# A change to a kernel

A Trainium2 kernel in raw Bass. Each change is traced through the code before it is run; then its result is given, and at the end why.

## The inputs

From the reference program:

~~~python
kernel_name = 'mk_flamingo_gated_d1_seqx_r4_667d55'
~~~

The reference program's inputs, by name, type and shape:

~~~text
x: float32 [8, 112, 256]
ctx_1024: float32 [8, 375, 256]
g_xattn: float32 [1]
g_ffn: float32 [1]
L0_xattn_Wq: float32 [256, 256]
L0_xattn_bq: float32 [256]
L0_xattn_Wk: float32 [256, 256]
L0_xattn_bk: float32 [256]
L0_xattn_Wv: float32 [256, 256]
L0_xattn_bv: float32 [256]
L0_xattn_Wo: float32 [256, 256]
L0_xattn_bo: float32 [256]
L0_ffn_gate_w: float32 [256, 8]
L0_ffn_gate_b: float32 [8]
L0_ffn_sw1: float32 [1, 256, 512]
L0_ffn_sb1: float32 [1, 512]
L0_ffn_sw2: float32 [1, 256, 256]
L0_ffn_sb2: float32 [1, 256]
L0_ffn_rw1: float32 [8, 256, 512]
L0_ffn_rb1: float32 [8, 512]
L0_ffn_rw2: float32 [8, 256, 256]
L0_ffn_rb2: float32 [8, 256]
~~~

## The kernel

This version passes the check below. Parts that the changes do not touch are left out, as marked.

~~~python
from contextlib import ExitStack
import concourse.bass as bass
from concourse import mybir
BF16 = mybir.dt.bfloat16
I32 = mybir.dt.int32
U32 = mybir.dt.uint32
F32 = mybir.dt.float32
F32R = mybir.dt.float32r
ALU = mybir.AluOpType
ACT = mybir.ActivationFunctionType
AX = mybir.AxisListType
B, S, D = 8, 112, 256
HEADS, HD = 16, 16
KC = D // 128
TOK = B * S
HALF = TOK // 2
G = 4
NG = HEADS // G
E = 9
ER = 8
F = 256
PIECES = 3
PW = 512
EPS = 1e-5
NEG = -1e30
LEAST = -3e38
PART = 128
TOP = 2
NT = TOP * TOK // PART + ER - 1
XG = 4
NV = 4
def block_kernel(nc, x, ctxT, wqT, wkT, wvT, woT, bqk, bvo, gates, gate_w, gate_b, w_all, b_routed,
                 b1_shared, b2_shared, out):
    with ExitStack() as ctx:
        def sb(name, shape, dt=F32, scope=ctx):
            return scope.enter_context(nc.sbuf_tensor(name, shape, dt))
        def sem(name):
            return ctx.enter_context(nc.semaphore(name))
        x_sb = sb("x_sb", [S, B, D])
        w_hi = sb("w_hi", [128, E * PIECES * PW], F32R)
        w_lo = sb("w_lo", [128, E * PIECES * PW], F32R)
        ident = sb("ident", [128, 128])
        ones_r = sb("ones_r", [128, 128], F32R)
        gate_cols = sb("gate_cols", [128, 2])
        tanh_gate = sb("tanh_gate", [128, 2])
        stats = sb("stats", [S, B, 6])
        meanvar = sb("meanvar", [S, B, 2])
        std = sb("std", [S, B])
        rstd = sb("rstd", [S, B])
        att = ctx.enter_context(ExitStack())
        ctxT_sb = sb("ctxT_sb", [128, KC, TOK], scope=att)
        xhatT = sb("xhatT", [128, KC, TOK], scope=att)
        wq_sb = sb("wq_sb", [128, KC, D], scope=att)
        wk_sb = sb("wk_sb", [128, KC, D], scope=att)
        wv_sb = sb("wv_sb", [128, KC, D], scope=att)
        wo_sb = sb("wo_sb", [128, KC, D], scope=att)
        bqk_sb = sb("bqk_sb", [128, 2, KC], scope=att)
        bvo_sb = sb("bvo_sb", [S, 2, D], scope=att)
        qT = sb("qT", [128, KC, TOK], scope=att)
        kT = sb("kT", [128, KC, TOK], scope=att)
        v_sb = sb("v_sb", [S, B, D], scope=att)
        mask = sb("mask", [S, S], scope=att)
        q_now = sb("q_now", [128, KC, S], scope=att)
        k_diag = sb("k_diag", [128, NG, G, 2, S], scope=att)
        v_pad = sb("v_pad", [S, HEADS // 2, 2, 2, HD], scope=att)
        raw = sb("raw", [128, PIECES, PW], scope=att)
        sc_sb = sb("sc_sb", [S, 2, G, S], scope=att)
        rowmax = sb("rowmax", [S, 2, G], scope=att)
        pT_sb = sb("pT_sb", [S, 2, G, S], scope=att)
        sums = sb("sums", [S, HEADS], scope=att)
        rsum = sb("rsum", [S, HEADS], scope=att)
        rexp = sb("rexp", [S, HEADS, HD], scope=att)
        rT_sb = sb("rT_sb", [128, KC, S], scope=att)
        oT_sb = sb("oT_sb", [128, KC, S], scope=att)
        y_sb = sb("y_sb", [S, D], scope=att)
        early = att.enter_context(ExitStack())
        xhat = sb("xhat", [S, B, D], scope=early)
        early.close()
        probs = sb("probs", [S, NG, G, S], scope=att)
        att.close()
        x2n_all = sb("x2n", [128, B * D])
        x2n = x2n_all[0:S, :].rearrange("p (b d) -> p b d", b=B)
        gw_sb = sb("gw_sb", [128, KC, ER])
        gb_sb = sb("gb_sb", [S, ER])
        b1s = sb("b1s", [128, 2 * KC])
        b1s_half = sb("b1s_half", [128, KC])
        b2s = sb("b2s", [S, D])
        bias = sb("bias", [128, 2 * F + D], F32R)
        pg = sb("pg", [S, B, ER])
        pg2 = sb("pg2", [S, B, ER])
# ... lines 91 to 93 left out
        first = sb("first", [S, B])
        hot = sb("hot", [S, TOP, B, ER])
        both = sb("both", [S, 2 * B, ER], BF16)
        iota8 = sb("iota8", [S, B, ER])
        before = sb("before", [S, S], BF16)
        ones_b = sb("ones_b", [S, 128], BF16)
        iota_j = sb("iota_j", [128, ER, 7])
# ... lines 101 to 162 left out
        x_rows = nc.dram_tensor("x_rows", [TOK, D], F32, kind="Internal").ap()
        y_rows = nc.dram_tensor("y_rows", [TOP * TOK + NT * PART, D], F32, kind="Internal").ap()
        bank = [ctx.enter_context(nc.psum_tensor(f"bank{n}", [128, 512], F32)) for n in range(8)]
        def grid(t, p, n, w):
            return t[0:p, 0:n * w].rearrange("p (n w) -> p n w", n=n)
# ... lines 168 to 180 left out
        s_wk, s_wv, s_wq, s_small, s_b, s_wo = (
            sem(n) for n in ("wk_in", "wv_in", "wq_in", "small_in", "biases_in", "wo_in"))
# ... lines 183 to 185 left out
        s_const, s_zero = sem("consts_ready"), sem("zeros_ready")
        s_k, s_kt = sem("k_projected"), sem("kT_ready")
        s_v, s_vs = sem("v_projected"), sem("v_ready")
        s_st2 = sem("meanvars_ready")
        s_st, s_stats, s_std, s_rstd, s_xh = (
            sem("stats_ready"), sem("meanvar_ready"), sem("std_ready"), sem("rstd_ready"), sem("xhat_ready"))
        s_xt, s_xts = sem("xhat_transposed"), sem("xhatT_ready")
        s_q, s_qt = sem("q_projected"), sem("qT_ready")
# ... lines 194 to 196 left out
        s_kd = [sem(f"k_diag_in{g}") for g in range(NG)]
        s_sc, s_mk, s_sh, s_ex, s_sum = (
            sem("scores_ready"), sem("scores_masked"), sem("scores_shifted"),
            sem("probs_ready"), sem("sums_ready"))
# ... lines 201 to 229 left out
        s_fin, s_out = sem("out_ready"), sem("out_stored")
        block = ctx.enter_context(nc.Block())
        def head_rows(h):
            return slice(HD * (h % 8), HD * (h % 8) + HD)
        @block.sync
        def _(sp):
            for n in range(2):
                sp.dma_start(x_sb[:, n * B // 2:(n + 1) * B // 2, :], x[:, n * B // 2:(n + 1) * B // 2, :])\
                    .then_inc(s_x[n], 16)
            sp.dma_start(bqk_sb[:, :, :], bqk).then_inc(s_small, 16)
            sp.dma_start(bvo_sb[:, :, :], bvo.partition_broadcast(S)).then_inc(s_small, 16)
            sp.dma_start(gate_cols[:, :], gates.partition_broadcast(128)).then_inc(s_small, 16)
            sp.dma_start(wv_sb[:, :, :], wvT).then_inc(s_wv, 16)
            sp.dma_start(wq_sb[:, :, :], wqT).then_inc(s_wq, 16)
            sp.dma_start(wo_sb[:, :, :], woT).then_inc(s_wo, 16)
            for j in range(PIECES):
                sp.dma_start(raw[:, j, :], w_all[j]).then_inc(s_raw[j], 16)
            def load_keys(p, g):
                for h in range(G * g, G * g + G):
                    sp.dma_start(k_diag[head_rows(h), g, h % G, :, :],
                                 kT[head_rows(h), h // 8, bass.ds(p * (2 * S), 2 * S)]).then_inc(s_kd[g], 16)
            sp.wait_ge(s_zero, 1)
            sp.wait_ge(s_kt, 2 * KC)
            for g in range(NG):
                load_keys(0, g)
            def load_weights(e, j):
                sp.wait_ge(s_wlo, PIECES * (e - 1) + j + 1)
                sp.dma_start(raw[:, j, :], w_all[bass.ds(PIECES * e + j, 1)].rearrange("a p n -> (a p) n"))\
                    .then_inc(s_raw[j], 16)
            with sp.Fori(0, B // 2 - 1) as p:
                for j in range(PIECES):
                    load_weights(2 * p + 1, j)
                for g in range(NG):
                    sp.wait_ge(s_sc, NG * (2 * p + 1) + g + 1)
                    load_keys(p + 1, g)
                    if g:
                        load_weights(2 * p + 2, g - 1)
            for e in (B - 1, B):
                for j in range(PIECES):
                    load_weights(e, j)
            sp.wait_ge(s_x2, B)
            sp.wait_ge(s_wlo, PIECES * E)
            sp.dma_start(gw_sb[:, :, :], gate_w).then_inc(s_gl, 16)
            sp.dma_start(gb_sb[:, :], gate_b.partition_broadcast(S)).then_inc(s_gl, 16)
            sp.dma_start(b_raw[:, :], b_routed).then_inc(s_b, 16)
            sp.dma_start(b1s[:, :], b1_shared).then_inc(s_b, 16)
            sp.dma_start(b2s[:, :], b2_shared.partition_broadcast(S)).then_inc(s_b, 16)
            for n in range(2):
                half = slice(n * B // 2, (n + 1) * B // 2)
                sp.wait_ge(s_xh, B + (n + 1) * B // 2)
                sp.dma_start(x_rows.rearrange("(b s) d -> s b d", s=S)[:, half, :], x2n[:, half, :])\
                    .then_inc(s_xr, 16)
            sp.wait_ge(s_brow, 2)
            sp.wait_ge(s_fc, 1)
            sp.dma_start(bias[0:ER, :].bitcast(F32), b_hi[:, :].bitcast(F32)).then_inc(s_bias, 16)
            sp.dma_start(bias[ER:2 * ER, :].bitcast(F32), b_lo[:, :].bitcast(F32)).then_inc(s_bias, 16)
            for n in range(2):
                sp.wait_ge(s_yw[n], 16 * ((NT + 1 - n) // 2))
            for b in range(B):
                sp.dma_start(y_back[:, :, b, :],
                             y_rows[0:TOP * TOK, :].rearrange("(k b s) d -> s k b d", k=TOP, s=S)[:, :, b, :])\
                    .then_inc(s_yback[b], 16)
            for b in range(B):
# ... lines 293 to 296 left out
        def _(pool):
            nc.gpsimd.memset(ident[:, :], 0.0).then_inc(s_const, 1)
            nc.gpsimd.memset(mask[:, :], 0.0).then_inc(s_const, 1)
            pool.wait_ge(s_const, 2)
            nc.gpsimd.affine_select(out=ident[:, :], in_=ident[:, :], compare_op=ALU.not_equal, fill=1.0,
                                    base=0, pattern=[[-1, 128]], channel_multiplier=1).then_inc(s_const, 1)
            nc.gpsimd.affine_select(out=mask[:, :], in_=mask[:, :], compare_op=ALU.is_ge, fill=NEG,
                                    base=0, pattern=[[-1, S]], channel_multiplier=1).then_inc(s_const, 1)
            nc.gpsimd.memset(k_diag[:, :, :, :, :], 0.0).then_inc(s_zero, 1)
            nc.gpsimd.memset(v_pad[:, :, :, :, :], 0.0).then_inc(s_const, 1)
            nc.gpsimd.memset(ones_r[:, :].bitcast(F32), 1.0).then_inc(s_const, 1)
            def split(e, j):
                    at = bass.ds(PW * (PIECES * e + j), PW)
                    pool.wait_ge(s_whi, PIECES * e + j + 1)
                    nc.gpsimd.tensor_tensor(w_lo[:, at], raw[:, j, :], w_hi[:, at], ALU.subtract)\
                        .then_inc(s_wlo, 1)
            def shift(b, g):
                pool.wait_ge(s_mk, NG * b + g + 1)
                nc.gpsimd.tensor_tensor(sc_sb[:, g % 2, :, :], sc_sb[:, g % 2, :, :],
                                        rowmax[:, g % 2, :].unsqueeze(2).to_broadcast([S, G, S]), ALU.subtract)\
                    .then_inc(s_sh, 1)
            with pool.Fori(0, B) as b:
                for g in range(NG):
                    shift(b, g)
                    if g:
                        split(b, g - 1)
            for j in range(PIECES):
                split(E - 1, j)
            pool.wait_ge(s_wlo, PIECES * E)
            pool.wait_ge(s_x2, B)
            nc.gpsimd.memset(bias[:, :].bitcast(F32), 0.0).then_inc(s_fc, 1)
            small = dict(allow_small_or_imprecise_dtypes=True)
            nc.gpsimd.iota(iota8[:, :, :], pattern=[[0, B], [1, ER]], base=0, channel_multiplier=0, **small)
# ... lines 330 to 333 left out
            nc.gpsimd.iota(row8[:, :], pattern=[[0, 1]], base=0, channel_multiplier=1, **small).then_inc(s_fc, 1)
            nc.gpsimd.iota(dump[:, :], pattern=[[-PART, NT]], base=-TOP * TOK, channel_multiplier=-1, **small)
            nc.gpsimd.iota(vals[:, :, 1], pattern=[[S, TOP * B]], base=0, channel_multiplier=1, **small)
            nc.gpsimd.memset(vals[:, :, 0], 1.0)
# ... lines 338 to 362 left out
            def gather(t):
                if t >= XG:
                    pool.wait_ge(s_xtp, t - XG + 1)
                nc.gpsimd.indirect_dma_start(
                    xg[:, t % XG, :], None, x_rows, bass.IndirectOffsetOnAxis(ap=tok_i[:, t:t + 1], axis=0),
                    bounds_check=TOK - 1).then_inc(s_xg[t % XG], 16)
            def scatter(t):
                pool.wait_ge(s_yo, t + 1)
                nc.gpsimd.indirect_dma_start(
                    y_rows, bass.IndirectOffsetOnAxis(ap=row_i[:, t:t + 1], axis=0), ye[:, t % 2, :], None,
                    bounds_check=TOP * TOK + NT * PART - 1).then_inc(s_yw[t % 2], 16)
            pool.wait_ge(s_idx, 1)
            pool.wait_ge(s_xr, 32)
            pool.wait_ge(s_us, 8)
            for t in range(NT + XG + 1):
                if t < NT:
                    gather(t)
                if t > XG:
                    scatter(t - XG - 1)
        @block.tensor
        def _(pe):
            def project(ps, w, rhs, m, n):
                for k in range(KC):
                    last = nc.tensor.matmul(ps[:, 0:HALF], w[:, k, m * 128:(m + 1) * 128],
                                            rhs[:, k, n * HALF:(n + 1) * HALF], start=(k == 0), stop=(k == KC - 1))
                return last
            pe.wait_ge(s_wk, 16)
            for n in range(2):
                pe.wait_ge(s_ctx[n], 16)
                for m in range(KC):
                    project(bank[2 * n + m], wk_sb, ctxT_sb, m, n).then_inc(s_k, 1)
            def values(p):
                if p >= 2:
                    pe.wait_ge(s_vs, p - 1)
                for b in (2 * p, 2 * p + 1):
                    for k in range(KC):
                        mm = nc.tensor.matmul(bank[6 + p % 2][0:S, (b % 2) * D:(b % 2 + 1) * D],
                                              ctxT_sb[:, k, b * S:(b + 1) * S], wv_sb[:, k, :],
                                              start=(k == 0), stop=(k == KC - 1))
                mm.then_inc(s_v, 1)
            pe.wait_ge(s_wv, 16)
            values(0)
            values(1)
            pe.wait_ge(s_const, 3)
            for n in range(2):
                for b in range(4 * n, 4 * n + 4):
                    pe.wait_ge(s_xh, b + 1)
                    for k in range(KC):
                        t = 2 * n + k
                        if b == 4 * n:
                            pe.wait_ge(s_kt, t + 1)
                        mm = nc.tensor.transpose(bank[t][:, (b % 4) * S:(b % 4 + 1) * S],
                                                 xhat[:, b, k * 128:(k + 1) * 128], ident[0:S, 0:S])
                mm.then_inc(s_xt, 1)
            pe.wait_ge(s_wq, 16)
            for n in range(2):
                pe.wait_ge(s_xts, KC * (n + 1))
                for m in range(KC):
                    if n:
                        pe.wait_ge(s_qt, m + 1)
                    project(bank[4 + m], wq_sb, xhatT, m, n).then_inc(s_q, 1)
            values(2)
            values(3)
            def scores(b, g, first):
                if g % 2 == 0:
                    pe.wait_ge(s_qn[g // 2], b + 1)
                pe.wait_ge(s_kd[g], 16 * G * (b // 2 + 1))
                if not (first and g < 2):
                    pe.wait_ge(s_mk, NG * b + g - 1)
                nc.tensor.matmul(sc_ps[g % 2], q_now[:, g // 2, :],
                                 k_diag[:, g, :, bass.ds(b % 2, 1), :].rearrange("p h o s -> p h (o s)"),
                                 start=True, stop=True).then_inc(s_sc, 1)
            def turn(b, g, first):
                pe.wait_ge(s_ex, NG * b + g + 1)
                if not (first and g < 2):
                    pe.wait_ge(s_pts, NG * b + g - 1)
                for h in range(G):
                    mm = nc.tensor.transpose(pT_ps[g % 2][:, h, :], probs[:, g, h, :], ident[0:S, 0:S])
                mm.then_inc(s_pt, 1)
            def pv(b, g, first):
                pe.wait_ge(s_pts, NG * b + g + 1)
                if g == 0:
                    pe.wait_ge(s_vp, b + 1)
                    if not first:
                        pe.wait_ge(s_on, b)
                for h in range(G):
                    pair = 2 * g + h // 2
                    at = 32 * (pair % 4)
                    mm = nc.tensor.matmul(oT_ps[at:at + 32, g // 2, :],
                                          v_pad[:, pair, h % 2, :, :].rearrange("p a d -> p (a d)"),
                                          pT_sb[:, g % 2, h, :], start=(h % 2 == 0), stop=(h % 2 == 1))
                mm.then_inc(s_pv, 1)
            def turn_rsum(b, first):
                pe.wait_ge(s_re, b + 1)
                if not first:
                    pe.wait_ge(s_rts, b)
                for k in range(KC):
                    mm = nc.tensor.transpose(rT_ps[:, k, :],
                                             rexp[:, 8 * k:8 * k + 8, :].rearrange("p a d -> p (a d)"),
                                             ident[0:S, 0:S])
                mm.then_inc(s_rt, 1)
            def out_proj(b, first):
                pe.wait_ge(s_on, b + 1)
                if first:
                    pe.wait_ge(s_wo, 16)
                    pe.wait_ge(s_vs, B // 2)
                else:
                    pe.wait_ge(s_yb, b)
                for k in range(KC):
                    mm = nc.tensor.matmul(y_ps, oT_sb[:, k, :], wo_sb[:, k, :], start=(k == 0), stop=(k == KC - 1))
                mm.then_inc(s_y, 1)
            def attend(i, now=True, before=True, last=True, first=False, second=False, third=False):
                for g in range(NG):
                    if now:
                        scores(i, g, first)
                    if last and g == 1:
                        out_proj(i - 2, third)
                    if before:
                        turn(i - 1, g, second)
                        if g:
                            pv(i - 1, g - 1, second)
                if before:
                    turn_rsum(i - 1, second)
                    pv(i - 1, NG - 1, second)
            attend(0, before=False, last=False, first=True)
            attend(1, last=False, second=True)
            attend(2, third=True)
            with pe.Fori(3, B) as i:
                attend(i)
            attend(B, now=False)
            out_proj(B - 1, False)
            for n in range(2):
                for b in range(4 * n, 4 * n + 4):
                    pe.wait_ge(s_xh, B + b + 1)
                    for k in range(KC):
                        mm = nc.tensor.transpose(bank[2 * n + k][:, (b % 4) * S:(b % 4 + 1) * S],
                                                 x2n[:, b, k * 128:(k + 1) * 128], ident[0:S, 0:S])
                mm.then_inc(s_x2t, 1)
            pe.wait_ge(s_gl, 32)
            for b in range(B):
                pe.wait_ge(s_x2t32, KC * (b // 4 + 1))
                for k in range(KC):
                    mm = nc.tensor.matmul(lg_ps[:, b, :], x2T[:, k, b * S:(b + 1) * S], gw_sb[:, k, :],
                                          start=(k == 0), stop=(k == KC - 1))
            mm.then_inc(s_lg, 1)
            SHARED = (E - 1) * PIECES * PW
            def shared_up(n):
                for m in range(KC):
                    for half in range(2):
# ... lines 512 to 522 left out
                        mm.then_inc(s_us, 1)
            pe.wait_ge(s_wlo, PIECES * E)
            pe.wait_ge(s_x2lo, 4)
            shared_up(0)
# ... lines 527 to 557 left out
            def split_product(ps, par, sel, parts_hi, parts_lo, col, width, bias_at):
                nc.tensor.matmul(ps, sel[:, par, :].to_broadcast([128, 128]), bias[:, bias_at:bias_at + width],
                                 start=True, stop=False)
                for k in range(KC):
                    rh = w_hi[:, bass.ds(col + k * width, width)]
                    rl = w_lo[:, bass.ds(col + k * width, width)]
                    nc.tensor.matmul(ps, parts_hi[:, par, k, :], rh, start=False, stop=False)
                    nc.tensor.matmul(ps, parts_hi[:, par, k, :], rl, start=False, stop=False)
                    mm = nc.tensor.matmul(ps, parts_lo[:, par, k, :], rh, start=False, stop=(k == KC - 1))
                return mm
            def turn_x(t, n, first):
                par = n % 2
                pe.wait_ge(s_xg[n], (t // XG + 1) * 16)
                if not first:
                    pe.wait_ge(s_xtl, t - 1)
                for k in range(KC):
                    mm = nc.tensor.transpose(xt_ps[par][:, k, :], xg[:, n, k * 128:(k + 1) * 128], ident[:, :])
                mm.then_inc(s_xtp, 1)
            def up(t, par, col, first):
                pe.wait_ge(s_xtl, t + 1)
                if not first:
                    pe.wait_ge(s_gg, t - 1)
                split_product(h_ps[par][:, :], par, sel_up, xT_hi, xT_lo, col, 2 * F, 0).then_inc(s_h, 1)
            def turn_g(t, par, first):
                pe.wait_ge(s_gg, t + 1)
                if not first:
                    pe.wait_ge(s_gtl, t - 1)
                for k in range(2):
                    mm = nc.tensor.transpose(gt_ps[par][:, k, :], gg[:, par, k * 128:(k + 1) * 128], ident[:, :])
                mm.then_inc(s_gt, 1)
            def down(t, par, col, first):
                pe.wait_ge(s_gtl, t + 1)
                if not first:
                    pe.wait_ge(s_yo, t - 1)
                split_product(ye_ps[par][:, 0:D], par, sel_down, gT_hi, gT_lo, col + 2 * PW, D, 2 * F).then_inc(s_ye, 1)
            def column(t):
                e = pe.value_load(tile_ei[0:1, bass.ds(t, 1)], min_val=0, max_val=ER - 1)
                return e * (PIECES * PW)
            def tile_step(t, n, first=False, second=False, third=False, more=True):
                par = n % 2
                if more:
                    turn_x(t + 1, (n + 1) % XG, first)
                up(t, par, column(t), first or second)
                if not first:
                    turn_g(t - 1, 1 - par, second or third)
                if third:
                    pe.wait_ge(s_yse, B // 2)
                if not (first or second):
                    down(t - 2, par, column(t - 2), third)
            pe.wait_ge(s_bias, 32)
# ... lines 608 to 613 left out
            tile_step(3, 3)
            with pe.Fori(XG, NT - 1, XG) as t:
                for n in range(XG):
                    tile_step(t + n, n)
            tile_step(NT - 1, 0, more=False)
            turn_g(NT - 1, 0, False)
            down(NT - 2, 1, column(NT - 2), False)
            down(NT - 1, 0, column(NT - 1), False)
        @block.scalar
        def _(act):
            act.dma_start(wk_sb[:, :, :], wkT).then_inc(s_wk, 16)
            for n in range(2):
                act.dma_start(ctxT_sb[:, :, n * HALF:(n + 1) * HALF], ctxT[:, :, n * HALF:(n + 1) * HALF])\
                    .then_inc(s_ctx[n], 16)
            nc.scalar.preload_act_table(ACT.Sqrt)
            act.wait_ge(s_small, 48)
            for n in range(2):
                for m in range(KC):
                    t = 2 * n + m
                    act.wait_ge(s_k, t + 1)
                    nc.scalar.activation(kT[:, m, n * HALF:(n + 1) * HALF], bank[t][:, 0:HALF], ACT.Identity,
                                         bias=bqk_sb[:, 1, m:m + 1]).then_inc(s_kt, 1)
            act.wait_ge(s_stats, 1)
            nc.scalar.activation(std[:, :], std[:, :], ACT.Sqrt).then_inc(s_std, 1)
            nc.scalar.activation(tanh_gate[:, :], gate_cols[:, :], ACT.Tanh).then_inc(s_tg, 1)
            for n in range(2):
                act.wait_ge(s_xt, n + 1)
                for k in range(KC):
                    nc.scalar.activation(xhatT[:, k, n * HALF:(n + 1) * HALF], bank[2 * n + k][:, 0:HALF],
                                         ACT.Copy).then_inc(s_xts, 1)
            for n in range(2):
                for m in range(KC):
                    act.wait_ge(s_q, 2 * n + m + 1)
                    nc.scalar.activation(qT[:, m, n * HALF:(n + 1) * HALF], bank[4 + m][:, 0:HALF], ACT.Identity,
                                         bias=bqk_sb[:, 0, m:m + 1]).then_inc(s_qt, 1)
            def take_queries(b, k, first=False):
                if not first:
                    act.wait_ge(s_sc, NG * (b - 1) + 2 * k + 2)
                nc.scalar.activation(q_now[:, k, :], qT[:, k, bass.ds(b * S, S)], ACT.Copy).then_inc(s_qn[k], 1)
            def take_values(b):
                for par in range(2):
                    ins = nc.scalar.activation(
                        v_pad[:, :, par, par, :],
                        v_sb[:, bass.ds(b, 1), :].rearrange("p o (a q d) -> p (o a) q d", q=2, d=HD)[:, :, par, :],
                        ACT.Copy)
                ins.then_inc(s_vp, 1)
            def exps(b, g, first):
                act.wait_ge(s_sh, NG * b + g + 1)
                if not first:
                    act.wait_ge(s_pt, NG * (b - 1) + g + 1)
                    act.wait_ge(s_sum, NG * (b - 1) + g + 1)
                nc.scalar.activation(probs[:, g, :, :], sc_sb[:, g % 2, :, :], ACT.Exp, scale=HD ** -0.5)\
                    .then_inc(s_ex, 1)
            def take_pT(b, g, first):
                act.wait_ge(s_pt, NG * b + g + 1)
                if not (first and g < 2):
                    act.wait_ge(s_pv, NG * b + g - 1)
                nc.scalar.activation(pT_sb[:, g % 2, :, :], pT_ps[g % 2], ACT.Copy).then_inc(s_pts, 1)
            def round_weights(e, j):
                act.wait_ge(s_raw[j], 16 * (e + 1))
                nc.scalar.activation(w_hi[:, bass.ds(PW * (PIECES * e + j), PW)], raw[:, j, :], ACT.Copy)\
                    .then_inc(s_whi, 1)
            def take_rT(b, first):
                act.wait_ge(s_rt, b + 1)
                if not first:
                    act.wait_ge(s_on, b)
                nc.scalar.activation(rT_sb[:, :, :], rT_ps, ACT.Copy).then_inc(s_rts, 1)
            def attend(i, now=True, before=True, more=True, first=False, second=False):
                for g in range(NG):
                    if before:
                        take_pT(i - 1, g, second)
                    if g == NG - 1 and before:
                        take_rT(i - 1, second)
                    if g == 0 and before:
                        exps(i - 1, NG - 1, second)
                    if g and now:
                        exps(i, g - 1, first)
                    if g >= 2 and more:
                        take_queries(i + 1, g - 2)
                    if g < PIECES:
                        round_weights(i, g)
                if before:
                    act.wait_ge(s_pv, NG * i)
                if now:
                    take_values(i)
            act.wait_ge(s_qt, 2 * KC)
            act.wait_ge(s_vs, B // 2)
            act.wait_ge(s_const, 6)
            for k in range(KC):
                take_queries(0, k, first=True)
            attend(0, before=False, first=True)
            attend(1, second=True)
            with act.Fori(2, B - 1) as i:
                attend(i)
            attend(B - 1, more=False)
            attend(B, now=False, more=False)
            nc.scalar.preload_act_table(ACT.Sqrt)
            act.wait_ge(s_stats, 2)
            nc.scalar.activation(std[:, :], std[:, :], ACT.Sqrt).then_inc(s_std, 1)
            nc.scalar.preload_act_table(ACT.Exp)
            for n in range(2):
                act.wait_ge(s_x2t, n + 1)
                for k in range(KC):
                    src, at = bank[2 * n + k][:, 0:HALF], slice(n * HALF, (n + 1) * HALF)
                    nc.scalar.activation(x2T[:, k, at], src, ACT.Copy).then_inc(s_x2t32, 1)
                for k in range(KC):
                    src, at = bank[2 * n + k][:, 0:HALF], slice(n * HALF, (n + 1) * HALF)
                    nc.scalar.activation(x2T_hi[:, k, at], src, ACT.Copy).then_inc(s_x2hi, 1)
            act.wait_ge(s_b, 48)
# ... lines 723 to 726 left out
            def shared_parts(t):
# ... lines 728 to 737 left out
                act.wait_ge(s_tha, t + 2)
                nc.scalar.activation(u, b, ACT.Copy, bias=1.0).then_inc(s_aa, 1)
                act.wait_ge(s_us, 2 * t + 2)
                act.wait_ge(s_aa, t + 1)
                nc.scalar.activation(b, bank[2 * m + 1][:, 0:HALF], ACT.Identity,
                                     bias=b1s[:, KC + m:KC + m + 1]).then_inc(s_bb, 1)
            def shared_high(t):
                m, at = t % 2, slice(t // 2 * HALF, (t // 2 + 1) * HALF)
                act.wait_ge(s_gs, t + 1)
                nc.scalar.activation(gs_hi[:, m, at], g_sh[:, m, at], ACT.Copy).then_inc(s_gsh, 1)
# ... lines 748 to 752 left out
            def take_x(t, par, first):
                act.wait_ge(s_xtp, t + 1)
                if not first:
                    act.wait_ge(s_h, t - 1)
                nc.scalar.activation(xT_hi[:, par, :, :], xt_ps[par], ACT.Copy).then_inc(s_xth, 1)
            def tanh_a(t, par, first):
                act.wait_ge(s_h, t + 1)
                if not first:
                    act.wait_ge(s_ug, t - 1)
                nc.scalar.activation(th[:, par, :], h_ps[par][:, 0:F], ACT.Tanh, scale=0.5).then_inc(s_th, 1)
            def take_g(t, par, first):
                act.wait_ge(s_gt, t + 1)
                if not first:
                    act.wait_ge(s_ye, t - 1)
                nc.scalar.activation(gT_hi[:, par, :, :], gt_ps[par], ACT.Copy).then_inc(s_gth, 1)
            def weigh(t, par, first):
                act.wait_ge(s_ye, t + 1)
                if not first:
                    act.wait_ge(s_yw[par], (t // 2) * 16)
                nc.scalar.activation(ye[:, par, :], ye_ps[par][:, 0:D], ACT.Copy, scale=slot_w[:, bass.ds(t, 1)])\
                    .then_inc(s_yo, 1)
            def tile_step(t, par, first=False, second=False, third=False, fourth=False, more=True, now=True):
                if now:
                    if more:
                        take_x(t + 1, 1 - par, first)
                    tanh_a(t, par, first or second)
                if not first:
                    take_g(t - 1, 1 - par, second or third)
                if not (first or second):
                    weigh(t - 2, par, third or fourth)
# ... lines 783 to 788 left out
            tile_step(3, 1, fourth=True)
            with act.Fori(4, NT - 1, 2) as t:
                tile_step(t, 0)
                tile_step(t + 1, 1)
# ... lines 793 to 796 left out
        def _(dve):
            def norm(src, dst, times):
                for b in range(B):
                    if times == 0:
                        if b % (B // 2) == 0:
                            dve.wait_ge(s_x[b // (B // 2)], 16)
                        nc.vector.bn_stats(stats[:, b, :], src[:, b, :]).then_inc(s_st, 1)
                for b in range(B):
                    dve.wait_ge(s_st, B * times + b + 1)
                    nc.vector.bn_aggr(meanvar[:, b, :], stats[:, b, :]).then_inc(s_st2, 1)
                dve.wait_ge(s_st2, B * (times + 1))
                nc.vector.tensor_scalar(std[:, :], meanvar[:, :, 1], EPS, None, ALU.add).then_inc(s_stats, 1)
                dve.wait_ge(s_std, times + 1)
                nc.vector.reciprocal(rstd[:, :], std[:, :]).then_inc(s_rstd, 1)
                dve.wait_ge(s_rstd, times + 1)
                for b in range(B):
                    nc.vector.tensor_scalar(dst[:, b, :], src[:, b, :], meanvar[:, b, 0:1], rstd[:, b:b + 1],
                                            ALU.subtract, ALU.mult).then_inc(s_xh, 1)
            norm(x_sb, xhat, 0)
            dve.wait_ge(s_small, 48)
            for p in range(B // 2):
                dve.wait_ge(s_v, p + 1)
                nc.vector.tensor_tensor(v_sb[:, 2 * p:2 * p + 2, :], grid(bank[6 + p % 2], S, 2, D),
                                        bvo_sb[:, 0:1, :].to_broadcast([S, 2, D]), ALU.add).then_inc(s_vs, 1)
            def mask_scores(g):
                for h in range(G):
                    ins = nc.vector.tensor_tensor_reduce(
                        out=sc_sb[:, g % 2, h, :], in0=sc_ps[g % 2][:, h, :], in1=mask[:, :], scale=1.0,
                        scalar=LEAST, op0=ALU.add, op1=ALU.max, accum_out=rowmax[:, g % 2, h:h + 1])
                ins.then_inc(s_mk, 1)
            def sum_probs(b, g):
                dve.wait_ge(s_ex, NG * b + g + 1)
                nc.vector.tensor_reduce(sums[:, G * g:G * g + G], probs[:, g, :, :], AX.X, ALU.add)\
                    .then_inc(s_sum, 1)
            def recip_sums(b, first):
                dve.wait_ge(s_sum, NG * (b + 1))
                nc.vector.reciprocal(rsum[:, :], sums[:, :]).then_inc(s_rs, 1)
                dve.wait_ge(s_rs, b + 1)
                if not first:
                    dve.wait_ge(s_rt, b)
                nc.vector.tensor_copy(rexp[:, :, :], rsum[:, :].unsqueeze(2).to_broadcast([S, HEADS, HD]))\
                    .then_inc(s_re, 1)
            def norm_outputs(b, first):
                dve.wait_ge(s_rts, b + 1)
                dve.wait_ge(s_pv, NG * (b + 1))
                if not first:
                    dve.wait_ge(s_y, b)
                nc.vector.tensor_tensor(oT_sb[:, :, :], oT_ps, rT_sb[:, :, :], ALU.mult).then_inc(s_on, 1)
            def residual(b):
                at = bass.ds(b, 1)
                dve.wait_ge(s_y, b + 1)
                nc.vector.tensor_tensor(y_sb[:, :], y_ps, bvo_sb[:, 1, :], ALU.add).then_inc(s_yb, 1)
                dve.wait_ge(s_yb, b + 1)
                xb = x_sb[:, at, :].rearrange("p o d -> p (o d)")
                nc.vector.scalar_tensor_tensor(out=xb, in0=y_sb[:, :], scalar=tanh_gate[0:S, 0:1], in1=xb,
                                               op0=ALU.mult, op1=ALU.add).then_inc(s_x2, 1)
                dve.wait_ge(s_x2, b + 1)
                nc.vector.bn_stats(stats[:, at, :].rearrange("p o d -> p (o d)"), xb).then_inc(s_st, 1)
            def attend(i, now=True, before=True, last=True, first=False, second=False):
                for g in range(NG):
                    if now:
                        dve.wait_ge(s_sc, NG * i + g + 1)
                    if now and g >= 2:
                        sum_probs(i, g - 2)
                    elif before and g < 2:
                        sum_probs(i - 1, g + 2)
                    if now:
                        mask_scores(g)
                    if g == 1 and before:
                        recip_sums(i - 1, second)
                    if g == 2 and last:
                        residual(i - 2)
                if before:
                    norm_outputs(i - 1, second)
            dve.wait_ge(s_tg, 1)
            dve.wait_ge(s_const, 4)
            attend(0, before=False, last=False, first=True)
            attend(1, last=False, second=True)
            with dve.Fori(2, B) as i:
                attend(i)
            attend(B, now=False)
            residual(B - 1)
            norm(x_sb, x2n, 1)
            dve.wait_ge(s_b, 48)
            nc.vector.tensor_copy(b_hi[:, :], b_raw[:, :]).then_inc(s_brow, 1)
            dve.wait_ge(s_brow, 1)
            nc.vector.tensor_tensor(b_lo[:, :], b_raw[:, :], b_hi[:, :], ALU.subtract).then_inc(s_brow, 1)
            steps = [0]
            def step(ins):
                steps[0] += 1
                ins.then_inc(s_chain, 1)
                dve.wait_ge(s_chain, steps[0])
            def over_e(t):
                return t.unsqueeze(2).to_broadcast([S, B, ER])
# ... lines 891 to 913 left out
            KB = TOP * B
# ... lines 915 to 945 left out
            def shared_low(t):
                m, at = t % 2, slice(t // 2 * HALF, (t // 2 + 1) * HALF)
                dve.wait_ge(s_gsh, t + 1)
                nc.vector.tensor_tensor(gs_lo[:, m, at], g_sh[:, m, at], gs_hi[:, m, at], ALU.subtract)\
                    .then_inc(s_gsl, 1)
# ... lines 951 to 974 left out
            def add_shared(b):
                at = bass.ds(b * D, D)
                nc.vector.scalar_tensor_tensor(out=x_flat[:, at], in0=x2n_all[0:S, at], scalar=tanh_gate[0:S, 1:2],
                                               in1=x_flat[:, at], op0=ALU.mult, op1=ALU.add).then_inc(s_xs, 1)
            def take_x(t, par, first):
                if not first:
                    dve.wait_ge(s_h, t - 1)
                nc.vector.tensor_copy(sel_up[:, par, :], e_hot[:, bass.ds(t, 1)])
                dve.wait_ge(s_xth, t + 1)
                nc.vector.tensor_tensor(xT_lo[:, par, :, :], xt_ps[par], xT_hi[:, par, :, :], ALU.subtract)\
                    .then_inc(s_xtl, 1)
            def gate(t, par, first):
                dve.wait_ge(s_th, t + 1)
                nc.vector.scalar_tensor_tensor(out=ug[:, par, :], in0=th[:, par, :], scalar=1.0,
                                               in1=h_ps[par][:, 0:F], op0=ALU.add, op1=ALU.mult).then_inc(s_ug, 1)
                dve.wait_ge(s_ug, t + 1)
                if not first:
                    dve.wait_ge(s_gt, t - 1)
                nc.vector.scalar_tensor_tensor(out=gg[:, par, :], in0=ug[:, par, :], scalar=0.5,
                                               in1=h_ps[par][:, F:2 * F], op0=ALU.mult, op1=ALU.mult).then_inc(s_gg, 1)
            def take_g(t, par, first=False):
                if not first:
                    dve.wait_ge(s_ye, t - 1)
                nc.vector.tensor_copy(sel_down[:, par, :], e_hot[:, bass.ds(t, 1)])
                dve.wait_ge(s_gth, t + 1)
                nc.vector.tensor_tensor(gT_lo[:, par, :, :], gt_ps[par], gT_hi[:, par, :, :], ALU.subtract)\
                    .then_inc(s_gtl, 1)
            def tile_step(t, par, first=False, second=False, third=False, more=True):
                if more:
                    take_x(t + 1, 1 - par, first)
                gate(t, par, first or second)
                if not first:
                    take_g(t - 1, 1 - par, second or third)
# ... lines 1008 to 1028 left out
def kernel(**inputs):
# ... lines 1030 to 1032 left out
    def rows(a):
        return np.ascontiguousarray(a.reshape(KC, 128, -1).transpose(1, 0, 2))
# ... lines 1035 to 1056 left out
    aps = [nc.dram_tensor(f"in_{n}", v.shape, F32, kind="ExternalInput").ap() for n, v in arrays.items()]
    out = nc.dram_tensor("out", (B, S, D), F32, kind="ExternalOutput").ap()
# ... lines 1059 to 1062 left out
~~~

## The check

Each version is built for the chip and then run in the instruction-level simulator with its race detector on. The run must end, and the outputs must be finite and agree with the reference within bounds. A version can fail by a data race, a semaphore race, a deadlock, NaN or inf, wrong values, a read of memory that it has not written, or a refusal by the build. The simulator fills memory that was never written with NaN and refuses most reads of bytes that still belong to an earlier tile.

## Change 1, to the kernel above

~~~diff
--- before.py
+++ after.py
@@ -40,7 +40,6 @@
         w_hi = sb("w_hi", [128, E * PIECES * PW], F32R)
         w_lo = sb("w_lo", [128, E * PIECES * PW], F32R)
         ident = sb("ident", [128, 128])
-        ones_r = sb("ones_r", [128, 128], F32R)
         gate_cols = sb("gate_cols", [128, 2])
         tanh_gate = sb("tanh_gate", [128, 2])
         stats = sb("stats", [S, B, 6])
@@ -48,35 +47,35 @@
         std = sb("std", [S, B])
         rstd = sb("rstd", [S, B])
         att = ctx.enter_context(ExitStack())
-        ctxT_sb = sb("ctxT_sb", [128, KC, TOK], scope=att)
-        xhatT = sb("xhatT", [128, KC, TOK], scope=att)
-        wq_sb = sb("wq_sb", [128, KC, D], scope=att)
-        wk_sb = sb("wk_sb", [128, KC, D], scope=att)
         wv_sb = sb("wv_sb", [128, KC, D], scope=att)
         wo_sb = sb("wo_sb", [128, KC, D], scope=att)
         bqk_sb = sb("bqk_sb", [128, 2, KC], scope=att)
         bvo_sb = sb("bvo_sb", [S, 2, D], scope=att)
         qT = sb("qT", [128, KC, TOK], scope=att)
         kT = sb("kT", [128, KC, TOK], scope=att)
-        v_sb = sb("v_sb", [S, B, D], scope=att)
+        xhat = sb("xhat", [S, B, D], scope=att)
+        v_sb = xhat
         mask = sb("mask", [S, S], scope=att)
         q_now = sb("q_now", [128, KC, S], scope=att)
-        k_diag = sb("k_diag", [128, NG, G, 2, S], scope=att)
+        k_diag = sb("k_diag", [128, NG, G, 4, S], scope=att)
         v_pad = sb("v_pad", [S, HEADS // 2, 2, 2, HD], scope=att)
         raw = sb("raw", [128, PIECES, PW], scope=att)
         sc_sb = sb("sc_sb", [S, 2, G, S], scope=att)
         rowmax = sb("rowmax", [S, 2, G], scope=att)
-        pT_sb = sb("pT_sb", [S, 2, G, S], scope=att)
         sums = sb("sums", [S, HEADS], scope=att)
         rsum = sb("rsum", [S, HEADS], scope=att)
+        probs = sb("probs", [S, NG, G, S], scope=att)
+        early = att.enter_context(ExitStack())
+        wq_sb = sb("wq_sb", [128, KC, D], scope=early)
+        wk_sb = sb("wk_sb", [128, KC, D], scope=early)
+        ctxT_sb = sb("ctxT_sb", [128, KC, TOK], scope=early)
+        xhatT = sb("xhatT", [128, KC, HALF], scope=early)
+        early.close()
+        pT_sb = sb("pT_sb", [S, 2, G, S], scope=att)
         rexp = sb("rexp", [S, HEADS, HD], scope=att)
         rT_sb = sb("rT_sb", [128, KC, S], scope=att)
         oT_sb = sb("oT_sb", [128, KC, S], scope=att)
         y_sb = sb("y_sb", [S, D], scope=att)
-        early = att.enter_context(ExitStack())
-        xhat = sb("xhat", [S, B, D], scope=early)
-        early.close()
-        probs = sb("probs", [S, NG, G, S], scope=att)
         att.close()
         x2n_all = sb("x2n", [128, B * D])
         x2n = x2n_all[0:S, :].rearrange("p (b d) -> p b d", b=B)
@@ -246,24 +245,29 @@
                 sp.dma_start(raw[:, j, :], w_all[j]).then_inc(s_raw[j], 16)
             def load_keys(p, g):
                 for h in range(G * g, G * g + G):
-                    sp.dma_start(k_diag[head_rows(h), g, h % G, :, :],
+                    sp.dma_start(k_diag[head_rows(h), g, h % G, bass.ds(p % 2 * 2, 2), :],
                                  kT[head_rows(h), h // 8, bass.ds(p * (2 * S), 2 * S)]).then_inc(s_kd[g], 16)
             sp.wait_ge(s_zero, 1)
+            sp.wait_ge(s_kt, KC)
+            for p in range(2):
+                for g in range(NG):
+                    load_keys(p, g)
             sp.wait_ge(s_kt, 2 * KC)
-            for g in range(NG):
-                load_keys(0, g)
             def load_weights(e, j):
                 sp.wait_ge(s_wlo, PIECES * (e - 1) + j + 1)
                 sp.dma_start(raw[:, j, :], w_all[bass.ds(PIECES * e + j, 1)].rearrange("a p n -> (a p) n"))\
                     .then_inc(s_raw[j], 16)
-            with sp.Fori(0, B // 2 - 1) as p:
+            with sp.Fori(0, B // 2 - 2) as p:
                 for j in range(PIECES):
                     load_weights(2 * p + 1, j)
                 for g in range(NG):
                     sp.wait_ge(s_sc, NG * (2 * p + 1) + g + 1)
-                    load_keys(p + 1, g)
+                    load_keys(p + 2, g)
                     if g:
                         load_weights(2 * p + 2, g - 1)
+            for e in (B - 3, B - 2):
+                for j in range(PIECES):
+                    load_weights(e, j)
             for e in (B - 1, B):
                 for j in range(PIECES):
                     load_weights(e, j)
@@ -304,7 +308,6 @@
                                     base=0, pattern=[[-1, S]], channel_multiplier=1).then_inc(s_const, 1)
             nc.gpsimd.memset(k_diag[:, :, :, :, :], 0.0).then_inc(s_zero, 1)
             nc.gpsimd.memset(v_pad[:, :, :, :, :], 0.0).then_inc(s_const, 1)
-            nc.gpsimd.memset(ones_r[:, :].bitcast(F32), 1.0).then_inc(s_const, 1)
             def split(e, j):
                     at = bass.ds(PW * (PIECES * e + j), PW)
                     pool.wait_ge(s_whi, PIECES * e + j + 1)
@@ -386,11 +389,25 @@
                     last = nc.tensor.matmul(ps[:, 0:HALF], w[:, k, m * 128:(m + 1) * 128],
                                             rhs[:, k, n * HALF:(n + 1) * HALF], start=(k == 0), stop=(k == KC - 1))
                 return last
-            pe.wait_ge(s_wk, 16)
-            for n in range(2):
+            def keys(n):
                 pe.wait_ge(s_ctx[n], 16)
+                if n:
+                    pe.wait_ge(s_xts, KC)
                 for m in range(KC):
                     project(bank[2 * n + m], wk_sb, ctxT_sb, m, n).then_inc(s_k, 1)
+            def turn_xhat(n):
+                for b in range(4 * n, 4 * n + 4):
+                    pe.wait_ge(s_xh, b + 1)
+                    for k in range(KC):
+                        mm = nc.tensor.transpose(bank[2 * n + 2 + k][:, (b % 4) * S:(b % 4 + 1) * S],
+                                                 xhat[:, b, k * 128:(k + 1) * 128], ident[0:S, 0:S])
+                mm.then_inc(s_xt, 1)
+            def queries(n):
+                pe.wait_ge(s_xts, KC * (n + 1))
+                for m in range(KC):
+                    if n:
+                        pe.wait_ge(s_kt, KC + m + 1)
+                    project(bank[4 - 2 * n + m], wq_sb, xhatT, m, 0).then_inc(s_q, 1)
             def values(p):
                 if p >= 2:
                     pe.wait_ge(s_vs, p - 1)
@@ -400,29 +417,14 @@
                                               ctxT_sb[:, k, b * S:(b + 1) * S], wv_sb[:, k, :],
                                               start=(k == 0), stop=(k == KC - 1))
                 mm.then_inc(s_v, 1)
+            pe.wait_ge(s_wk, 16)
+            keys(0)
+            pe.wait_ge(s_const, 3)
+            turn_xhat(0)
+            pe.wait_ge(s_wq, 16)
+            queries(0)
             pe.wait_ge(s_wv, 16)
             values(0)
-            values(1)
-            pe.wait_ge(s_const, 3)
-            for n in range(2):
-                for b in range(4 * n, 4 * n + 4):
-                    pe.wait_ge(s_xh, b + 1)
-                    for k in range(KC):
-                        t = 2 * n + k
-                        if b == 4 * n:
-                            pe.wait_ge(s_kt, t + 1)
-                        mm = nc.tensor.transpose(bank[t][:, (b % 4) * S:(b % 4 + 1) * S],
-                                                 xhat[:, b, k * 128:(k + 1) * 128], ident[0:S, 0:S])
-                mm.then_inc(s_xt, 1)
-            pe.wait_ge(s_wq, 16)
-            for n in range(2):
-                pe.wait_ge(s_xts, KC * (n + 1))
-                for m in range(KC):
-                    if n:
-                        pe.wait_ge(s_qt, m + 1)
-                    project(bank[4 + m], wq_sb, xhatT, m, n).then_inc(s_q, 1)
-            values(2)
-            values(3)
             def scores(b, g, first):
                 if g % 2 == 0:
                     pe.wait_ge(s_qn[g // 2], b + 1)
@@ -430,7 +432,7 @@
                 if not (first and g < 2):
                     pe.wait_ge(s_mk, NG * b + g - 1)
                 nc.tensor.matmul(sc_ps[g % 2], q_now[:, g // 2, :],
-                                 k_diag[:, g, :, bass.ds(b % 2, 1), :].rearrange("p h o s -> p h (o s)"),
+                                 k_diag[:, g, :, bass.ds(b % 4, 1), :].rearrange("p h o s -> p h (o s)"),
                                  start=True, stop=True).then_inc(s_sc, 1)
             def turn(b, g, first):
                 pe.wait_ge(s_ex, NG * b + g + 1)
@@ -484,7 +486,19 @@
                 if before:
                     turn_rsum(i - 1, second)
                     pv(i - 1, NG - 1, second)
-            attend(0, before=False, last=False, first=True)
+            pe.wait_ge(s_kt, KC)
+            scores(0, 0, True)
+            values(1)
+            scores(0, 1, True)
+            keys(1)
+            scores(0, 2, True)
+            pe.wait_ge(s_qt, KC)
+            turn_xhat(1)
+            scores(0, 3, True)
+            queries(1)
+            values(2)
+            values(3)
+            pe.wait_ge(s_qt, 2 * KC)
             attend(1, last=False, second=True)
             attend(2, third=True)
             with pe.Fori(3, B) as i:
@@ -626,26 +640,27 @@
                 act.dma_start(ctxT_sb[:, :, n * HALF:(n + 1) * HALF], ctxT[:, :, n * HALF:(n + 1) * HALF])\
                     .then_inc(s_ctx[n], 16)
             nc.scalar.preload_act_table(ACT.Sqrt)
-            act.wait_ge(s_small, 48)
-            for n in range(2):
-                for m in range(KC):
-                    t = 2 * n + m
-                    act.wait_ge(s_k, t + 1)
-                    nc.scalar.activation(kT[:, m, n * HALF:(n + 1) * HALF], bank[t][:, 0:HALF], ACT.Identity,
-                                         bias=bqk_sb[:, 1, m:m + 1]).then_inc(s_kt, 1)
             act.wait_ge(s_stats, 1)
             nc.scalar.activation(std[:, :], std[:, :], ACT.Sqrt).then_inc(s_std, 1)
+            act.wait_ge(s_small, 48)
             nc.scalar.activation(tanh_gate[:, :], gate_cols[:, :], ACT.Tanh).then_inc(s_tg, 1)
-            for n in range(2):
+            def take_keys(n):
+                for m in range(KC):
+                    act.wait_ge(s_k, 2 * n + m + 1)
+                    nc.scalar.activation(kT[:, m, n * HALF:(n + 1) * HALF], bank[2 * n + m][:, 0:HALF], ACT.Identity,
+                                         bias=bqk_sb[:, 1, m:m + 1]).then_inc(s_kt, 1)
+            def take_xhatT(n):
                 act.wait_ge(s_xt, n + 1)
+                if n:
+                    act.wait_ge(s_q, KC)
                 for k in range(KC):
-                    nc.scalar.activation(xhatT[:, k, n * HALF:(n + 1) * HALF], bank[2 * n + k][:, 0:HALF],
+                    nc.scalar.activation(xhatT[:, k, :], bank[2 * n + 2 + k][:, 0:HALF],
                                          ACT.Copy).then_inc(s_xts, 1)
-            for n in range(2):
+            def take_qT(n):
                 for m in range(KC):
                     act.wait_ge(s_q, 2 * n + m + 1)
-                    nc.scalar.activation(qT[:, m, n * HALF:(n + 1) * HALF], bank[4 + m][:, 0:HALF], ACT.Identity,
-                                         bias=bqk_sb[:, 0, m:m + 1]).then_inc(s_qt, 1)
+                    nc.scalar.activation(qT[:, m, n * HALF:(n + 1) * HALF], bank[4 - 2 * n + m][:, 0:HALF],
+                                         ACT.Identity, bias=bqk_sb[:, 0, m:m + 1]).then_inc(s_qt, 1)
             def take_queries(b, k, first=False):
                 if not first:
                     act.wait_ge(s_sc, NG * (b - 1) + 2 * k + 2)
@@ -696,12 +711,27 @@
                     act.wait_ge(s_pv, NG * i)
                 if now:
                     take_values(i)
-            act.wait_ge(s_qt, 2 * KC)
-            act.wait_ge(s_vs, B // 2)
-            act.wait_ge(s_const, 6)
+            take_keys(0)
+            take_xhatT(0)
+            take_qT(0)
+            act.wait_ge(s_qt, KC)
             for k in range(KC):
                 take_queries(0, k, first=True)
-            attend(0, before=False, first=True)
+            take_keys(1)
+            exps(0, 0, True)
+            round_weights(0, 0)
+            take_xhatT(1)
+            exps(0, 1, True)
+            round_weights(0, 1)
+            take_queries(1, 0)
+            take_qT(1)
+            exps(0, 2, True)
+            round_weights(0, 2)
+            take_queries(1, 1)
+            act.wait_ge(s_vs, B // 2)
+            act.wait_ge(s_const, 5)
+            act.wait_ge(s_qt, 2 * KC)
+            take_values(0)
             attend(1, second=True)
             with act.Fori(2, B - 1) as i:
                 attend(i)
@@ -814,7 +844,7 @@
                                             ALU.subtract, ALU.mult).then_inc(s_xh, 1)
             norm(x_sb, xhat, 0)
             dve.wait_ge(s_small, 48)
-            for p in range(B // 2):
+            def add_bv(p):
                 dve.wait_ge(s_v, p + 1)
                 nc.vector.tensor_tensor(v_sb[:, 2 * p:2 * p + 2, :], grid(bank[6 + p % 2], S, 2, D),
                                         bvo_sb[:, 0:1, :].to_broadcast([S, 2, D]), ALU.add).then_inc(s_vs, 1)
@@ -870,7 +900,15 @@
                     norm_outputs(i - 1, second)
             dve.wait_ge(s_tg, 1)
             dve.wait_ge(s_const, 4)
-            attend(0, before=False, last=False, first=True)
+            for g in range(NG):
+                if g < 2:
+                    add_bv(g)
+                dve.wait_ge(s_sc, g + 1)
+                if g >= 2:
+                    sum_probs(0, g - 2)
+                mask_scores(g)
+            add_bv(2)
+            add_bv(3)
             attend(1, last=False, second=True)
             with dve.Fori(2, B) as i:
                 attend(i)
~~~

### Trace

1. Hunks, in order.
- `ones_r` and its memset go, which costs one `s_const` increment.
- SBUF is laid out anew: `v_sb = xhat`, `k_diag` has 4 batch slots, `xhatT` is HALF wide, and `early` holds wq, wk, ctxT and xhatT, with pT_sb, rexp, rT_sb, oT_sb and y_sb over it.
- SP: `load_keys(0,g)` and `load_keys(1,g)` come up front after `s_kt >= KC`. The loop has 2 trips and loads p+2. Weights 5 and 6 move after it.
- PE: keys, turn_xhat, queries and values are interleaved with batch 0's scores; scores read slot `b % 4`.
- ACT and DVE: matching interleaves, and the `s_const` wait goes from 6 to 5.

2. Space, per partition.
- Persistent: w_hi and w_lo 110592, x_sb 8192, ident 512, small tensors 336, total 119632.
- `att`: wv and wo 4096, bqk 16, bvo 2048, qT and kT 14336, xhat 8192, mask 448, q_now 896, k_diag 28672, v_pad 2048, raw 6144, sc_sb 3584, rowmax, sums and rsum 160, probs 7168, total 77808.
- `early`: 2048 + 2048 + 7168 + 3584 = 14848.
- The sum is 212288, against about 208 KiB usable. It fits with about 500 bytes over, and rounding the few small tensors to 32 bytes adds well under that.

3. Is pT_sb written over live wq and wk? pT_sb covers bytes 0 to 3584 of `early`, so wq and most of wk. The first write is `take_pT(0, 0)` after `s_pt >= 1`. PE issues that transpose after `queries(1)` and `values(3)`, and the Trainium skill's tensor engine page has matmuls complete in program order. rexp reaches into ctxT. DVE writes it after `s_sum >= 4`, which needs `exps(0, 3)`, which ACT runs behind `take_pT(0, 0)`. rT_sb, oT_sb and y_sb come later still. Ordered.

4. Does v_sb destroy xhat too early? `add_bv(0)` and `add_bv(1)` write batches 0 to 3 after `s_v` 1 and 2; `values(0)` and `values(1)` follow `turn_xhat(0)`. `add_bv(2)` needs `s_v >= 3`, after `turn_xhat(1)`. No live xhat is lost.

5. PSUM banks.
- keys(0) uses 0,1. turn_xhat(0) uses 2,3 and queries(0) uses 4,5.
- keys(1) returns to 2,3 after `s_xts >= KC`. turn_xhat(1) takes 4,5 after `s_qt >= KC`.
- queries(1) takes 2,3 after `s_kt >= KC + m + 1`. values(2) and values(3) wait on `s_vs` 1 and 2.
- The single xhatT half is rewritten after `s_q >= KC`, and queries(1) waits for `s_xts >= 4`.
- The lines giving sc_ps, pT_ps and the others their banks are left out. PE waits `s_kt >= KC` before the first score, and for `s_qt >= 2 * KC` before attend(1). No conflict shows in print.

6. Can the new start deadlock?
- ACT does std first, so DVE finishes xhat and PE passes turn_xhat(0) and queries(0).
- ACT gives take_queries(0, 0/1) before `take_keys(1)`. scores(0,0) and (0,1) run, then keys(1) frees ACT.
- scores(0,2) needs `s_mk >= 1`. DVE gets there after add_bv(0) and `s_sc >= 1`.
- exps(0,0) needs `s_sh >= 1`, which Pool gives after mask 1. DVE's sum_probs(0,0) then proceeds.
- scores(0,3) needs mk 2, which is present. queries(1) needs xts 4, from take_xhatT(1), which precedes exps(0,1).
- `take_queries(1, 1)` needs sc 4, already issued. `s_vs >= 4` comes from add_bv(3), after values(3).
- attend(1): scores(1,0) needs mk 3. No cycle.
- s_const: ident 3, mask 4, v_pad 5, which agrees with the wait for 5.

7. Key slots. p = 0,1 fill slots 0,1 and 2,3. Their kT columns, 0 to 447, are exactly half 0, so `s_kt >= KC` covers them. Trip p=0 loads p+2 = 2 into slots 0,1 after `s_sc >= 4 + g + 1`, meaning batch 1 of that group has been read. Trip p=1 loads 3 into slots 2,3 after `s_sc >= 12 + g + 1`. Batch 7 reads slot 3. Weights: trips cover e = 1 to 4, then 5, 6, 7, 8. Data slots and expert counts agree.

8. Does the wait on the keys identify its DMAs? `pe.wait_ge(s_kd[g], 16 * G * (b // 2 + 1))` is 64 for b = 0 and 1. The increments are `.then_inc(s_kd[g], 16)` from four DMAs per (p, g). SP issues:
- p=0: g0 to g3, 16 DMAs.
- p=1: g0 to g3, 16 more, with no wait between.

So s_kd[0] has eight DMAs in flight, 128 in all, when PE waits for 64. May issue order on SP's queue save it? The Trainium skill's DMA page says completion is not FIFO per issuing engine. It warns that two in-flight DMAs sharing one semaphore can satisfy the earlier wait with the later one's engine completions. Nothing else orders them. For example, p=0's h=3 DMA may lack 2 engine increments while p=1's h=0 has already given 2; 64 is reached and `scores(0, 0, True)` reads slot 0 incomplete.

9. Did the earlier code have this overlap? There, `load_keys(p + 1, g)` followed `s_wait` on `s_sc >= NG*(2p+1)+g+1`, and that score had itself waited for 64·(p+1), so all prior increments of s_kd[g] had landed. Now, in the loop at p=0, SP loads p=2 after batch 1's score, which proves only 64, while p=1's 64 may be outstanding. Batch 2's wait for 128 can then be met by p=2's increments. The same holds at p=1 for the wait of 192. The ambiguity recurs in steady state.

10. Correction to step 9's wording: the earlier wait is `sp.wait_ge(s_sc, ...)`; the argument is unchanged.

11. Remaining overlays. x2n (8192 bytes) now lies over wv, wo, bqk, bvo and the start of qT. DVE writes it after `residual(B - 1)`, which follows the last out_proj, and ACT's last qT reads precede scores already finished. The following buffers land in qT after `s_x2 >= B`. Several later tensors, whose sizes are in left-out lines, may lie over raw; that is not judged. Use of ones_r in left-out lines cannot be seen.

12. Weighing. Banks, overlays, the slot cycle and progress all close on printed lines. The s_kd wait is open from its first use: increments of two different load groups can meet it. The resulting possible stale read of k_diag is its consequence, so the semaphore race ranks before the data race. The forecast is that the race detector reports a semaphore race on s_kd.

Verdict before the run: it fails with a semaphore race (chance of passing: 13 in 100).

### Result

The version failed with a semaphore race.

~~~text
SemaphoreRace: SP (I-81) increments semaphore 133:k_diag_in0 from 64 to 80 and is not ordered after PE (I-798)'s wait for it >= 64, which can be met by SP (I-65) (incremented it to 16), SP (I-66) (incremented it to 32), SP (I-67) (incremented it to 48), SP (I-68) (incremented it to 64) and also by SP (I-66) (incremented it to 32), SP (I-67) (incremented it to 48), SP (I-68) (incremented it to 64) and this update: on hardware the wait may pass after either.
~~~

## Trying a fix

Steps 8 and 9 found this: I-798 is PE's wait for 64 on `k_diag_in0`; I-81 is p=1's first increment. SP must await each group's earlier increments before reissuing, both up front and in the loop. One dynamic PE wait rules out choosing parity semaphores there.

~~~diff
--- before.py
+++ after.py
@@ -252,4 +252,6 @@
             for p in range(2):
                 for g in range(NG):
+                    if p:
+                        sp.wait_ge(s_kd[g], 16 * G)
                     load_keys(p, g)
             sp.wait_ge(s_kt, 2 * KC)
@@ -263,4 +265,5 @@
                 for g in range(NG):
                     sp.wait_ge(s_sc, NG * (2 * p + 1) + g + 1)
+                    sp.wait_ge(s_kd[g], 16 * G * (p + 2))
                     load_keys(p + 2, g)
                     if g:
~~~

Increments of p=1 now follow the counted 64; loads of p=2 and p=3 follow 128 and 192. Each such total comes only from DMAs already issued, so SP's waits add no cycle. Slots, counts and space stay as they were. What remains open is the moved layout: later tensors in left-out lines may now lie over `raw` and reach it before Pool's last split. Passing is still the likelier outcome. Chance of passing: 75 in 100.

The patched version passed the check.

The pass confirms the ordering on `s_kd` in the simulator; the patched version was not run on a chip. The patch cures the fault and gives up the overlap of successive loads of one group, keeping the four slots and loading two pairs ahead. "rules out" and "SP must await" are too strong: with `pe.Fori(3, B)` and SP's two-trip loop unrolled, PE and SP could pick a semaphore by pair parity. The forecast's concern about `raw` was a guess at left-out lines.

## Why change 1 failed

A count identifies finished loads when no later load can supply part of it. The message names p=1's first load of group 0 as one that can, and the Trainium skill's DMA page gives the reason: completion is not FIFO per issuing engine. Before the change, the `s_sc` wait ahead of each further load protected these lines, because that score had waited for all earlier key increments of its group. On a chip a score could then read zeros, or in the loop an older pair's keys, from `k_diag` (inferred, not run).

The trace in hindsight. The forecast was right. Steps 8 and 9 decided it and hold: the up-front loads and the loop share the ambiguity. The misquoted `s_wait` in step 9 was corrected in step 10.

The recounted space, 119632 + 77808 + 14848 = 212288 bytes, stands. The patched version's pass supports the closures on space, overlays, banks and progress in the simulator. Steps 5 and 11 left bank assignments, uses of `ones_r` and later tensors over `raw` open because of left-out lines; the pass settles these for the check.

To carry over. When a change issues loads further ahead on a shared DMA semaphore, check for each wait that the increments it does not count are ordered after that wait or after the increments it does count; a free destination slot does not show that.
